# A change to a kernel

A Trainium2 kernel in raw Bass. Each change is traced through the code before it is run; then its result is given, and at the end why.

## The inputs

The reference program's inputs, by name, type and shape:

~~~text
dense_ctx: float32 [1024, 16]
ids: int32 [1024, 39]
tbl_0: float32 [1250, 16]
tbl_1: float32 [12500, 16]
tbl_2: float32 [125000, 16]
tbl_3: float32 [1000, 16]
tbl_4: float32 [125000, 16]
tbl_5: float32 [1250, 16]
tbl_6: float32 [125000, 16]
tbl_7: float32 [1250, 16]
tbl_8: float32 [125000, 16]
tbl_9: float32 [1000, 16]
tbl_10: float32 [125000, 16]
tbl_11: float32 [1250, 16]
tbl_12: float32 [125000, 16]
tbl_13: float32 [125000, 16]
tbl_14: float32 [1250, 16]
tbl_15: float32 [1250, 16]
tbl_16: float32 [125000, 16]
tbl_17: float32 [1000, 16]
tbl_18: float32 [125000, 16]
tbl_19: float32 [1000, 16]
tbl_20: float32 [12500, 16]
tbl_21: float32 [1000, 16]
tbl_22: float32 [1000, 16]
tbl_23: float32 [125000, 16]
tbl_24: float32 [1250, 16]
tbl_25: float32 [125000, 16]
tbl_26: float32 [125000, 16]
tbl_27: float32 [12500, 16]
tbl_28: float32 [1250, 16]
tbl_29: float32 [1000, 16]
tbl_30: float32 [1250, 16]
tbl_31: float32 [125000, 16]
tbl_32: float32 [125000, 16]
tbl_33: float32 [1250, 16]
tbl_34: float32 [1250, 16]
tbl_35: float32 [1000, 16]
tbl_36: float32 [12500, 16]
tbl_37: float32 [12500, 16]
tbl_38: float32 [1250, 16]
W_top1: float32 [208, 512]
b_top1: float32 [512]
W_top2: float32 [512, 256]
b_top2: float32 [256]
W_top3: float32 [256, 1]
L0_rec_W0: float32 [1521, 128]
L0_rec_W1: float32 [2496, 128]
~~~

## The kernel

This version passes the check below. Lines that stand in the diff are not repeated here, as marked.

~~~python
from contextlib import ExitStack
import numpy as np
import concourse.bass as bass
from concourse import mybir
ALU = mybir.AluOpType
ACT = mybir.ActivationFunctionType
AX = mybir.AxisListType
F32 = mybir.dt.float32
F32R = mybir.dt.float32r
BF16 = mybir.dt.bfloat16
I32 = mybir.dt.int32
P = 128
BATCH, FIELDS, DIM, MAPS = 1024, 39, 16, 128
NEXT = MAPS // 2
DENSE, TOP1, TOP2 = 16, 512, 256
BLOCKS = BATCH // P
QUARTERS = 4
TILES = BLOCKS * QUARTERS
DT = DIM // QUARTERS
BANK = 512
COLS = DT * P
PAIR = 2
WIDE = PAIR * COLS
SHIFTS = FIELDS // 2 + 1
REP = 3
ROWS0 = REP * FIELDS
CH0 = -(-SHIFTS // REP)
CH1 = -(-FIELDS // 2)
PARTS = 3
# ... lines 30 to 65 stand in the diff
    for s in range(SHIFTS):
        for f in range(FIELDS):
            g = (f + s) % FIELDS
            a[s % REP * FIELDS + f, s // REP] = f * FIELDS + g
            if s:
                b[s % REP * FIELDS + f, s // REP] = g * FIELDS + f
    return a, b
def selections():
    sel = np.zeros((PARTS, FIELDS, SELS, P), np.float32)
    for s in range(SHIFTS):
        for f in range(FIELDS):
            for g in (f, (f + s) % FIELDS):
                sel[:, g, s // REP, s % REP * FIELDS + f] = 1
    for f in range(FIELDS):
        sel[:, f, CH0 + f // 2, f % 2 * NEXT:f % 2 * NEXT + NEXT] = 1
    return sel.reshape(PARTS * FIELDS, SELS, P)
def own_squares():
    fold = np.zeros((ROWS0, CH0, FIELDS), np.float32)
    for s in range(SHIFTS):
        for f in range(FIELDS):
            for g in {f, (f + s) % FIELDS}:
                fold[s % REP * FIELDS + f, s // REP, g] = -1 if s else 2
    return fold
def build(nc, ids, tables, sel_in, fold_in, w0a_in, w0b_in, w1_in, dense_in, top1_in, b1_in, top2_in, b2_in,
          top3_in, eye_in, out):
# ... lines 91 to 124 stand in the diff
        def sem(name):
# ... lines 126 to 131 stand in the diff
        hid = sb("hid", [P, RING, COLS])
        maps = sb("maps", [P, 2, QUARTERS, COLS])
        squares = sb("squares", [P, NSQ, WIDE])
        products = sb("products", [P, NKEPT, WIDE])
        zh = sb("zh", [P, NBUF, WIDE], F32R)
        zl = sb("zl", [P, NBUF, WIDE], F32R)
        wh = sb("wh", [P, SELS, MAPS], F32R)
        wl = sb("wl", [P, SELS, MAPS], F32R)
# ... lines 140 to 160 stand in the diff
        ids_loaded = sem("ids_loaded")
        w_loaded = sem("w_loaded")
        sel_loaded = sem("sel_loaded")
        top_loaded = sem("top_loaded")
# ... lines 165 to 170 stand in the diff
        filled = sem("filled")
        copied = sem("copied")
        squared = sem("squared")
        multiplied = sem("multiplied")
        rounded = sem("rounded")
        low_v = sem("low_v")
        low_p = sem("low_p")
        summed = sem("summed")
        hid_ready = sem("hid_ready")
        direct_ready = sem("direct_ready")
# ... lines 181 to 229 stand in the diff
        def _(pool):
            def gather(f):
                pool.indirect_dma_start(rows[:, f * DIM:(f + 1) * DIM], None, tables[f],
                                        bass.IndirectOffsetOnAxis(ap=ids_now[:, f:f + 1], axis=0)).then_inc(gathered, 16)
            def gather_share(tables_, n, of):
                k = len(tables_)
                for f in tables_[k * n // of:k * (n + 1) // of]:
                    gather(f)
            def slots_of(e, i):
                if e < 0:
                    return
                b, at = place_of(e)
                start = GATHER_FIRST if e >= head else per_block - head
                if at == start and b + 2 < BLOCKS:
                    pool.wait_ge(ids_loaded, 16 * (b + 3) + i * 16)
                    pool.wait_ge(split, 4 * (b + 1) + 2 + i * 4)
                s = e - LOW_LAG
                if kind_of(s) == "0":
                    pool.wait_ge(squared, through("steps0", s, i))
# ... lines 249 to 255 stand in the diff
                if at >= start and b + 2 < BLOCKS:
                    gather_share(range(FIRST_TABLES), at - start, per_block - start)
                if at < GATHER_REST and 0 <= b < BLOCKS - 1:
                    gather_share(range(FIRST_TABLES, FIELDS), at, GATHER_REST)
            pool.wait_ge(ids_loaded, 16)
            for f in range(FIELDS):
                gather(f)
            timeline(pool, slots_of)
        @block.vector
        def _(dve):
            rows_df = rows[:].rearrange("p (f d) -> p d f", d=DIM)
            def split_rows(n, b, i):
                if n == 0:
# ... lines 269 to 274 stand in the diff
                if n == 1:
                    ins = dve.tensor_tensor(rest[:], rows_df, parts[:, :, 0, :], ALU.subtract)
                if n == 2:
                    ins = dve.tensor_copy(parts[:, :, 1, :], rest[:])
                if n == 3:
# ... lines 280 to 312 stand in the diff
                for c in range(BLOCKS):
                    if last["0", QUARTERS * c + QUARTERS - 1] + SUM_LAG == e:
                        sum_dims(0, feat_d, NEXT, c, i, direct_ready, direct_feats)
                    if last["1", QUARTERS * c + QUARTERS - 1] + SUM_LAG == e:
                        sum_dims(1, feat_c, 0, c, i, cur_ready, cur_feats)
            dve.memset(feat_d[0:NEXT, :], 0.0).then_inc(setup_v, 1)
            w0h = wh[0:ROWS0, 0:CH0, :].rearrange("p c m -> p (c m)")
            w0l = wl[0:ROWS0, 0:CH0, :].rearrange("p c m -> p (c m)")
            w1h = wh[:, CH0:SELS, :].rearrange("p c m -> p (c m)")
            w1l = wl[:, CH0:SELS, :].rearrange("p c m -> p (c m)")
            dve.wait_ge(w_loaded, 64)
            dve.tensor_tensor(stage_w0a, stage_w0a, stage_w0b, ALU.add).then_inc(setup_v, 1)
# ... lines 325 to 332 stand in the diff
            dve.tensor_copy(w0h, stage_w0a)
            dve.tensor_copy(w1h, stage_w1).then_inc(setup_v, 1)
            dve.wait_ge(setup_v, 5)
            dve.tensor_tensor(w0l, stage_w0a, w0h.bitcast(F32), ALU.subtract)
            dve.tensor_tensor(w1l, stage_w1, w1h.bitcast(F32), ALU.subtract).then_inc(w_ready, 1)
# ... lines 338 to 368 stand in the diff
                act.wait_ge(summed, through("steps", last["0", tile], i))
                act.activation(hid[0:NEXT, tile % RING, :], a[0:NEXT], ACT.Relu)
                act.activation(hid[NEXT:P, tile % RING, :], a[0:NEXT], ACT.Relu).then_inc(hid_ready, 1)
                if tile >= QUARTERS and tile % QUARTERS == 0:
                    act.wait_ge(direct_feats, tile // QUARTERS + i)
                act.activation(maps[NEXT:P, 0, tile % QUARTERS, :], a[NEXT:P], ACT.Relu).then_inc(direct_ready, 1)
            def relu1(tile, i):
                act.wait_ge(summed, through("steps", last["1", tile], i))
# ... lines 377 to 385 stand in the diff
                    copy_out(e, i)
                for tile in range(TILES):
                    if last["0", tile] + RELU_LAG == e:
                        relu0(tile, i)
# ... lines 390 to 434 stand in the diff
            def product(e, i, low):
# ... lines 436 to 448 stand in the diff
                    ins.then_inc(summed, 1)
                    return
                if c == 0 and kind == "0" and tile == 2:
# ... lines 452 to 458 stand in the diff
                else:
                    pe.wait_ge(rounded, through("steps1", e, i))
                for n in chunks:
                    for w_ in (wh, wl):
# ... lines 463 to 473 stand in the diff
                ins = pe.matmul(acc[0][0:FIELDS, 0:MAPS], fold[:, c, :], stage_w0a[:, c * MAPS:(c + 1) * MAPS],
                                start=(c == 0), stop=(c == CH0 - 1))
# ... lines 476 to 504 stand in the diff
    nc = bacc.Bacc("TRN2", target_bir_lowering=False, num_devices=1)
    arrays = {}
    def given(name, a):
        a = np.ascontiguousarray(a)
        arrays[name] = a
        return nc.dram_tensor(name, a.shape, mybir.dt.from_np(a.dtype), kind="ExternalInput").ap()
    def rows_of(w, index):
        w = np.concatenate([w, np.zeros((1, w.shape[1]), w.dtype)])
        return w[index].reshape(index.shape[0], -1)
    w0 = np.asarray(inputs["L0_rec_W0"])
    w1 = np.asarray(inputs["L0_rec_W1"])
    a, b = pairs()
    w1_at = np.arange(CH1)[None, :] * P + np.arange(P)[:, None]
    w1_at[w1_at >= FIELDS * NEXT] = -1
    t1 = np.asarray(inputs["W_top1"])
    top1 = np.zeros((P, 2, TOP1), t1.dtype)
    top1[:, 0] = t1[NEXT:NEXT + MAPS]
    top1[NEXT:, 1] = t1[0:NEXT]
    top1[0:DENSE, 1] = t1[NEXT + MAPS:]
    args = [
        given("ids_dram", np.asarray(inputs["ids"]).reshape(BLOCKS, P, FIELDS)),
        [given(f"tbl_{f}_dram", np.asarray(inputs[f"tbl_{f}"])) for f in range(FIELDS)],
        given("sel_dram", selections().reshape(PARTS * FIELDS, SELS * P)),
        given("fold_dram", own_squares()),
# ... lines 529 to 535 stand in the diff
        given("b2_dram", np.asarray(inputs["b_top2"]).reshape(-1, P).T),
        given("top3_dram", np.asarray(inputs["W_top3"]).reshape(-1, P).T),
        given("eye_dram", np.eye(P, dtype=np.float32)),
        nc.dram_tensor("y_dram", (1, BATCH), F32, kind="ExternalOutput").ap(),
    ]
    build(nc, *args)
    r = run_bass_kernel_spmd(nc, [arrays], core_ids=[0])
    return r.results[0]["y_dram"].reshape(BATCH, 1)
~~~

## The check

Each version is built for the chip and then run in the instruction-level simulator with its race detector on. The run must end, and the outputs must be finite and agree with the reference within bounds. A version can fail by a data race, a semaphore race, a deadlock, NaN or inf, wrong values, a read of memory that it has not written, or a refusal by the build. The simulator fills memory that was never written with NaN and refuses most reads of bytes that still belong to an earlier tile.

## Change 1, to the kernel above

~~~diff
--- before.py
+++ after.py
@@ -30,36 +30,52 @@
 SELS = CH0 + CH1
 STEPS0 = -(-CH0 // PAIR)
 STEPS1 = CH1 // PAIR
-TILE_EVENTS = "110" * STEPS0 + "1T1"
-AHEAD = {"1": 0, "0": 2, "T": 3}
-POOL_LOW = (0,)
+BLOCK_EVENTS = ("1D0110110110DT1", "1D01101M10110DT1", "1D01N10110110DT1", "1DY0110110110DT1")
+AHEAD = {"1": 0, "P": 0, "D": 0, "0": 2, "T": 3}
+LAYER1 = "1PD"
+TOWER = "MNY"
 RING = 4
 LOOK = 3
 PE_LOW_LAG = 1
 HEAD_EVENTS = [("T", 0), ("T", 1)] + [("0", 0)] * STEPS0 + [("0", 1)] * STEPS0 + [("T", 2)] + [("-", None)] * 4
+TAIL_EVENTS = [("-", None)] * 6 + [(k, BLOCKS - 1) for k in TOWER]
 SLOTS = 3
 NBUF = 7
 NSQ = 4
-NKEPT = 2
+NKEPT = 4
+STORE_LAG = 2
+LEAD = 4
 LOW_LAG = 1
 RELU_LAG = 3
 SUM_LAG = RELU_LAG + 2
-GATHER_FIRST, FIRST_TABLES = 21, 29
+GATHER_FIRST, FIRST_TABLES = 21, 30
 GATHER_REST = 13
 SPLIT_AT = 16
 def plan():
     events, done = [], {}
-    def add(kind, tile):
-        if tile is None or tile < TILES:
-            n = done.get((kind, tile), 0)
-            done[kind, tile] = n + 1
-            events.append((kind, tile, PAIR * n))
+    def add(kind, at):
+        if kind in AHEAD and at >= TILES:
+            return
+        if kind in TOWER and at < 0:
+            kind = "-"
+        layer = "1" if kind in LAYER1 else kind
+        n = done.get((layer, at), 0)
+        done[layer, at] = n + 1
+        events.append((kind, at, PAIR * n))
     for kind, tile in HEAD_EVENTS:
         add(kind, tile)
     for t in range(TILES):
-        for kind in TILE_EVENTS:
-            add(kind, t + AHEAD[kind])
+        for kind in BLOCK_EVENTS[t % QUARTERS]:
+            add(kind, t // QUARTERS - 1 if kind in TOWER else t + AHEAD[kind])
+    for kind, b in TAIL_EVENTS:
+        add(kind, b)
     return events
+def spread_steps():
+    found = set()
+    for kinds in BLOCK_EVENTS:
+        steps = [k for k in kinds if k in LAYER1]
+        found |= {n for n, k in enumerate(steps) if k == "D"}
+    return sorted(found)
 def pairs():
     a = -np.ones((ROWS0, CH0), np.int64)
     b = -np.ones((ROWS0, CH0), np.int64)
@@ -91,34 +107,40 @@
     events = plan()
     n_ev = len(events)
     head = len(HEAD_EVENTS)
-    per_tile = len(TILE_EVENTS)
-    per_block = QUARTERS * per_tile
-    tile_at = [head + per_tile * t for t in range(TILES - max(AHEAD.values()))]
+    per_block = sum(map(len, BLOCK_EVENTS))
+    block_at = [head + per_block * b for b in range(BLOCKS)]
     KR = PARTS * FIELDS
-    counted = {"fills": "T01p", "steps": "01p", "copies": "T", "steps0": "0", "steps1": "1p",
-               "kept": "p", "low_v": "1", "low_p": "0p"}
-    def by_pool(e):
-        return events[e][0] == "0" or (events[e][0] == "1" and e >= head and
-                                       (e - head) % per_tile in POOL_LOW and (e - head) // per_tile < len(tile_at))
+    SPREAD = spread_steps()
+    FIELDS_STEP = 2 * PAIR
+    NF = FIELDS_STEP * len(SPREAD)
+    counted = {"fills": "T01P" + TOWER, "slots": "T01PMN", "steps": "01PD", "copies": "T", "steps0": "0",
+               "steps1": LAYER1, "kept": "PD", "low_v": "1", "low_p": "0PD"}
     upto = {}
     for name, kinds in counted.items():
         n, upto[name] = 0, []
-        for e, (kind, _, _) in enumerate(events):
-            n += ("p" if kind == "1" and by_pool(e) else kind) in kinds
+        for kind, _, _ in events:
+            n += kind in kinds
             upto[name].append(n)
-    a_block = {name: to[tile_at[2 * QUARTERS]] - to[tile_at[QUARTERS]] for name, to in upto.items()}
+    a_block = {name: to[block_at[2]] - to[block_at[1]] for name, to in upto.items()}
+    assert not (a_block["slots"] % SLOTS or a_block["steps"] % NBUF or a_block["steps0"] % NSQ or a_block["kept"] % NKEPT)
     def through(name, e, i):
         return upto[name][e] + i * a_block[name]
     first, last = {}, {}
     for e, (kind, tile, c) in enumerate(events):
-        first.setdefault((kind, tile), e)
-        last[kind, tile] = e
+        layer = "1" if kind in LAYER1 else kind
+        first.setdefault((layer, tile), e)
+        last[layer, tile] = e
     def buf(e):
         return (upto["steps"][e] - 1) % NBUF
     def sq(e):
         return (upto["steps0"][e] - 1) % NSQ
     def kept(e):
         return (upto["kept"][e] - 1) % NKEPT
+    def slot_of(e):
+        return slot[(upto["slots"][e] - 1) % SLOTS]
+    def user_before(e, name, back):
+        n = upto[name][e] - back
+        return None if n < 1 else upto[name].index(n)
     with ExitStack() as ctx:
         def sb(name, shape, dt=F32):
             return ctx.enter_context(nc.sbuf_tensor(name, shape, dt))
@@ -126,6 +148,8 @@
             return ctx.enter_context(nc.semaphore(name))
         ids_now = sb("ids_now", [P, FIELDS], I32)
         rows = sb("rows", [P, FIELDS * DIM])
+        rows_kept = sb("rows_kept", [P, DIM, NF])
+        xrows = sb("xrows", [NF, RING, COLS])
         rest = sb("rest", [P, DIM, FIELDS])
         parts = sb("parts", [P, DIM, PARTS, FIELDS], BF16)
         xparts = sb("xparts", [KR, RING, COLS], BF16)
@@ -140,21 +164,22 @@
         sel = sb("sel", [KR, SELS, P], BF16)
         fold = sb("fold", [ROWS0, CH0, FIELDS])
         eye = sb("eye", [P, P], BF16)
-        feat_c = sb("feat_c", [P, BATCH])
-        feat_d = sb("feat_d", [P, BATCH])
+        eye_f = sb("eye_f", [P, P])
+        feat_c = sb("feat_c", [P, P])
+        feat_d = sb("feat_d", [P, P])
+        act1 = sb("act1", [P, TOP1 // P, P])
+        act2 = sb("act2", [P, TOP2 // P, P])
         top1 = sb("top1", [P, 2, TOP1])
         top2 = sb("top2", [P, TOP1 // P, TOP2])
         top3 = sb("top3", [P, TOP2 // P])
         b1 = sb("b1", [P, TOP1 // P])
         b2 = sb("b2", [P, TOP2 // P])
         y_row = sb("y_row", [1, BATCH])
-        stage_sel = sb("stage_sel", [KR, SELS * P])
+        x_dram = nc.dram_tensor("x_dram", (RING, 2, NF // 2, COLS), F32, kind="Internal").ap()
+        stage_sel = maps[:].rearrange("p a q c -> p (a q c)")[0:KR, 0:SELS * P]
         stage_w1 = squares[:].rearrange("p a c -> p (a c)")[:, 0:CH1 * MAPS]
         stage_w0a = squares[:].rearrange("p a c -> p (a c)")[0:ROWS0, CH1 * MAPS:SELS * MAPS]
-        stage_w0b = maps[:].rearrange("p a q c -> p (a q c)")[0:ROWS0, 0:CH0 * MAPS]
-        stage_eye = maps[:].rearrange("p a q c -> p (a q c)")[:, CH0 * MAPS:CH0 * MAPS + P]
-        act1 = squares[:].rearrange("p a c -> p (a c)").rearrange("p (m n) -> p m n", m=TOP1 // P)
-        act2 = maps[:].rearrange("p a q c -> p (a q c)")[:, 0:TOP2 // P * BATCH].rearrange("p (m n) -> p m n", m=TOP2 // P)
+        stage_w0b = products[:, 0, 0:CH0 * MAPS][0:ROWS0]
         psum = ctx.enter_context(nc.psum_tensor("psum", [P, 8, BANK], F32))
         slot = [psum[:, PAIR * s:PAIR * s + PAIR, :] for s in range(SLOTS)]
         acc = [psum[:, SLOTS * PAIR + s, :] for s in range(2)]
@@ -165,6 +190,9 @@
         gathered = sem("gathered")
         split = sem("split")
         setup_v = sem("setup_v")
+        spread = [sem(f"spread{n}") for n in range(NKEPT)]
+        x_stored = sem("x_stored")
+        dense_loaded = sem("dense_loaded")
         folded = sem("folded")
         w_ready = sem("w_ready")
         sel_ready = sem("sel_ready")
@@ -181,49 +209,84 @@
         cur_ready = sem("cur_ready")
         direct_feats = sem("direct_feats")
         cur_feats = sem("cur_feats")
-        top1_mm = sem("top1_mm")
         top1_act = sem("top1_act")
-        top2_mm = sem("top2_mm")
         top2_act = sem("top2_act")
-        top3_mm = sem("top3_mm")
         y_ready = sem("y_ready")
         stored = sem("stored")
         block = ctx.enter_context(nc.Block())
         loop_from, loop_to = 1, BLOCKS - 2
         def timeline(engine, slots_of):
-            for e in range(-LOOK, tile_at[QUARTERS * loop_from]):
+            for e in range(-max(LOOK, LEAD), block_at[loop_from]):
                 slots_of(e, 0)
             with engine.Fori(0, loop_to - loop_from) as i:
-                for e in range(tile_at[QUARTERS * loop_from], tile_at[QUARTERS * (loop_from + 1)]):
+                for e in range(block_at[loop_from], block_at[loop_from + 1]):
                     slots_of(e, i)
-            for e in range(tile_at[QUARTERS * loop_to], n_ev + SUM_LAG + 4):
+            for e in range(block_at[loop_to], n_ev + SUM_LAG):
                 slots_of(e, 0)
+        def wait_low(engine, e, i):
+            if events[e][0] == "1":
+                engine.wait_ge(low_v, through("low_v", e, i))
+            else:
+                engine.wait_ge(low_p, through("low_p", e, i))
+        def spreads(e):
+            return sum(events[x][0] == "D" and kept(x) == kept(e) for x in range(e + 1))
         def kind_of(e):
             return events[e][0] if 0 <= e < n_ev else None
         def place_of(e):
             return (e - head) // per_block, (e - head) % per_block
         @block.sync
         def _(sp):
-            def load_ids(b):
-                sp.dma_start(ids_now[:], ids[b]).then_inc(ids_loaded, 16)
-            load_ids(0)
+            def spread_x(e, i):
+                _, tile, c = events[e]
+                sp.wait_ge(x_stored, 16 * (tile + 1) + i * (16 * QUARTERS))
+                was = user_before(e, "kept", NKEPT)
+                if was is not None:
+                    wait_low(sp, was, i)
+                row = FIELDS_STEP * SPREAD.index(c // PAIR)
+                for half in range(2):
+                    src = x_dram[tile % RING, half, row // 2:row // 2 + PAIR, :]
+                    sp.dma_start(products[half * NEXT:half * NEXT + NEXT, kept(e), :].rearrange("p (n c) -> p n c", n=PAIR),
+                                 src.partition_broadcast(NEXT)).then_inc(spread[kept(e)], 16)
+            def store_x(e, i):
+                tile = events[e][1]
+                sp.wait_ge(copied, through("copies", e, i))
+                sp.dma_start(x_dram[tile % RING].rearrange("h n c -> (h n) c"), xrows[:, tile % RING, :]).then_inc(x_stored, 16)
+            def load_ids(b, i):
+                src = ids[b] if isinstance(i, int) else ids[bass.ds(b + i, 1)].rearrange("a p f -> (a p) f")
+                sp.dma_start(ids_now[:], src).then_inc(ids_loaded, 16)
+            def load_dense(b, i):
+                src = dense_in[b] if isinstance(i, int) else dense_in[bass.ds(b + i, 1)].rearrange("a d n -> (a d) n")
+                sp.dma_start(feat_d[0:DENSE, :], src).then_inc(dense_loaded, 16)
+            def slots_of(e, i):
+                b, at = place_of(e)
+                if kind_of(e + LEAD) == "D":
+                    spread_x(e + LEAD, i)
+                if kind_of(e - STORE_LAG) == "T":
+                    store_x(e - STORE_LAG, i)
+                if e >= head and at == GATHER_FIRST - 3 and b + 2 < BLOCKS:
+                    sp.wait_ge(gathered, (b + 2) * (16 * FIELDS) + i * (16 * FIELDS))
+                    load_ids(b + 2, i)
+                if kind_of(e - 1) == "M" and events[e - 1][1] + 1 < BLOCKS:
+                    sp.wait_ge(filled, through("fills", e - 1, i))
+                    load_dense(events[e - 1][1] + 1, i)
+            load_ids(0, 0)
             sp.dma_start(stage_w0a, w0a_in).then_inc(w_loaded, 16)
             sp.dma_start(stage_w0b, w0b_in).then_inc(w_loaded, 16)
             sp.dma_start(fold[:], fold_in).then_inc(w_loaded, 16)
             sp.dma_start(stage_w1, w1_in).then_inc(w_loaded, 16)
-            sp.dma_start(stage_sel[:], sel_in).then_inc(sel_loaded, 16)
-            sp.dma_start(stage_eye, eye_in).then_inc(sel_loaded, 16)
+            sp.dma_start(stage_sel, sel_in).then_inc(sel_loaded, 16)
+            sp.dma_start(eye_f[:], eye_in).then_inc(sel_loaded, 16)
             sp.dma_start(top1[:], top1_in).then_inc(top_loaded, 16)
             sp.dma_start(top2[:], top2_in).then_inc(top_loaded, 16)
             sp.dma_start(top3[:], top3_in).then_inc(top_loaded, 16)
             sp.dma_start(b1[:], b1_in).then_inc(top_loaded, 16)
             sp.dma_start(b2[:], b2_in).then_inc(top_loaded, 16)
             sp.wait_ge(setup_v, 1)
-            sp.dma_start(feat_d[0:DENSE, :], dense_in).then_inc(top_loaded, 16)
-            with sp.Fori(1, BLOCKS) as b:
-                sp.wait_ge(gathered, b * (16 * FIELDS))
-                sp.dma_start(ids_now[:], ids[bass.ds(b, 1)].rearrange("a p f -> (a p) f")).then_inc(ids_loaded, 16)
-            sp.wait_ge(y_ready, 2)
+            load_dense(0, 0)
+            sp.wait_ge(gathered, 16 * FIELDS)
+            load_ids(1, 0)
+            timeline(sp, slots_of)
+            sp.wait_ge(y_ready, BLOCKS)
             sp.dma_start(out, y_row[:]).then_inc(stored, 16)
             sp.wait_ge(stored, 16)
         @block.gpsimd
@@ -249,7 +312,7 @@
                     k, q, w = buf(s), sq(s), COLS * min(PAIR, CH0 - events[s][2])
                     pool.tensor_tensor(zl[0:ROWS0, k, 0:w], squares[0:ROWS0, q, 0:w],
                                        zh[0:ROWS0, k, 0:w].bitcast(F32), ALU.subtract).then_inc(low_p, 1)
-                if kind_of(s) == "1" and by_pool(s):
+                if kind_of(s) in ("P", "D"):
                     pool.wait_ge(rounded, through("steps1", s, i))
                     pool.tensor_tensor(zl[:, buf(s), :], products[:, kept(s), :], zh[:, buf(s), :].bitcast(F32),
                                        ALU.subtract).then_inc(low_p, 1)
@@ -269,6 +332,10 @@
                     dve.wait_ge(gathered, 16 * FIELDS * (b + 1) + i * (16 * FIELDS))
                     if b > 0:
                         dve.wait_ge(filled, through("fills", first["T", QUARTERS * b - 1], i))
+                    for k, step in enumerate(SPREAD):
+                        to = rows_kept[:].rearrange("p d (h n) -> p d n h", h=2)[:, :, k * PAIR:(k + 1) * PAIR, :]
+                        src = rows_df[:, :, step * FIELDS_STEP:(step + 1) * FIELDS_STEP]
+                        dve.tensor_copy(to, src.rearrange("p d (n h) -> p d n h", h=2))
                     ins = dve.tensor_copy(parts[:, :, 0, :], rows_df)
                 else:
                     dve.wait_ge(split, 4 * b + n + i * 4)
@@ -280,33 +347,37 @@
                     ins = dve.tensor_tensor(parts[:, :, 2, :], rest[:], parts[:, :, 1, :], ALU.subtract)
                 ins.then_inc(split, 1)
             def multiply(e, i):
-                _, tile, c = events[e]
+                kind, tile, c = events[e]
                 if c == 0:
                     dve.wait_ge(hid_ready, tile + 1 + i * QUARTERS)
-                dve.wait_ge(filled, through("fills", e, i))
-                s = to = slot[e % SLOTS]
-                if by_pool(e):
-                    to = products[:, kept(e), :].rearrange("p (a b) -> p a b", a=PAIR)
-                    if upto["kept"][e] > NKEPT:
-                        was = max(x for x in range(e) if upto["kept"][x] == upto["kept"][e] - NKEPT and by_pool(x)
-                                  and events[x][0] == "1")
-                        dve.wait_ge(low_p, through("low_p", was, i))
-                dve.tensor_tensor(to, s, hid[:, tile % RING:tile % RING + 1, :].to_broadcast([P, PAIR, COLS]),
+                to = products[:, kept(e), :].rearrange("p (a b) -> p a b", a=PAIR)
+                if kind == "D":
+                    src = to
+                    dve.wait_ge(spread[kept(e)], 32 * spreads(e) + i * (32 * a_block["kept"] // NKEPT))
+                else:
+                    src = slot_of(e)
+                    dve.wait_ge(filled, through("fills", e, i))
+                    if kind == "1":
+                        to = src
+                    elif user_before(e, "kept", NKEPT) is not None:
+                        wait_low(dve, user_before(e, "kept", NKEPT), i)
+                dve.tensor_tensor(to, src, hid[:, tile % RING:tile % RING + 1, :].to_broadcast([P, PAIR, COLS]),
                                   ALU.mult).then_inc(multiplied, 1)
             def low(e, i):
                 dve.wait_ge(rounded, through("steps1", e, i))
-                dve.tensor_tensor(zl[:, buf(e), :], slot[e % SLOTS].rearrange("p a b -> p (a b)"),
+                dve.tensor_tensor(zl[:, buf(e), :], slot_of(e).rearrange("p a b -> p (a b)"),
                                   zh[:, buf(e), :].bitcast(F32), ALU.subtract).then_inc(low_v, 1)
             def sum_dims(which, feat, lo, b, i, ready, feats):
                 dve.wait_ge(ready, QUARTERS * (b + 1) + i * QUARTERS)
-                to = feat[lo:P, b * P:b * P + P] if isinstance(i, int) else feat[lo:P, bass.ds(b * P + i * P, P)]
-                dve.tensor_reduce(to, maps[lo:P, which].rearrange("p q (d b) -> p b (q d)", d=DT),
+                if b > 0:
+                    dve.wait_ge(filled, through("fills", first["M", b - 1], i))
+                dve.tensor_reduce(feat[lo:P, :], maps[lo:P, which].rearrange("p q (d b) -> p b (q d)", d=DT),
                                   AX.X, ALU.add).then_inc(feats, 1)
             def slots_of(e, i):
                 b, at = place_of(e)
-                if kind_of(e) == "1":
+                if kind_of(e) in ("1", "P", "D"):
                     multiply(e, i)
-                if kind_of(e - LOW_LAG) == "1" and not by_pool(e - LOW_LAG):
+                if kind_of(e - LOW_LAG) == "1":
                     low(e - LOW_LAG, i)
                 if e >= head and b + 1 < BLOCKS and SPLIT_AT <= at < SPLIT_AT + 4:
                     split_rows(at - SPLIT_AT, b + 1, i)
@@ -325,8 +396,8 @@
             dve.wait_ge(setup_v, 2)
             dve.tensor_scalar(stage_w0a, stage_w0a, 0.5, None, ALU.mult).then_inc(setup_v, 1)
             dve.wait_ge(sel_loaded, 32)
-            dve.tensor_copy(sel[:].rearrange("p s m -> p (s m)"), stage_sel[:])
-            dve.tensor_copy(eye[:], stage_eye).then_inc(sel_ready, 1)
+            dve.tensor_copy(sel[:].rearrange("p s m -> p (s m)"), stage_sel)
+            dve.tensor_copy(eye[:], eye_f[:]).then_inc(sel_ready, 1)
             dve.wait_ge(folded, 1)
             dve.tensor_copy(stage_w0a[0:FIELDS, 0:MAPS], acc[0][0:FIELDS, 0:MAPS]).then_inc(setup_v, 1)
             dve.wait_ge(setup_v, 4)
@@ -338,31 +409,29 @@
             for n in range(4):
                 split_rows(n, 0, 0)
             timeline(dve, slots_of)
-            for n in range(2):
-                dve.wait_ge(top3_mm, n + 1)
-                dve.tensor_copy(y_row[:, n * BANK:(n + 1) * BANK], psum[0:1, 4 + n, :]).then_inc(y_ready, 1)
         @block.scalar
         def _(act):
             def copy_out(e, i):
                 act.wait_ge(filled, through("fills", e, i))
-                src = slot[e % SLOTS][0:KR, 0, :].bitcast(BF16)[:, 0:COLS]
-                act.copy(xparts[:, events[e][1] % RING, :], src).then_inc(copied, 1)
+                src = slot_of(e)[0:KR, 0, :].bitcast(BF16)[:, 0:COLS]
+                act.copy(xparts[:, events[e][1] % RING, :], src)
+                act.copy(xrows[:, events[e][1] % RING, :], slot_of(e)[0:NF, 1, :]).then_inc(copied, 1)
             def square(e, i):
                 act.wait_ge(filled, through("fills", e, i))
-                if upto["steps0"][e] > NSQ:
-                    was = max(x for x in range(e) if upto["steps0"][x] == upto["steps0"][e] - NSQ and events[x][0] == "0")
-                    act.wait_ge(low_p, through("low_p", was, i))
+                was = user_before(e, "steps0", NSQ)
+                if was is not None:
+                    wait_low(act, was, i)
                 if upto["steps"][e] > NBUF:
                     act.wait_ge(summed, through("steps", e, i) - NBUF)
                 n = min(PAIR, CH0 - events[e][2])
-                src = slot[e % SLOTS][0:ROWS0, 0:n, :].rearrange("p a b -> p (a b)")
+                src = slot_of(e)[0:ROWS0, 0:n, :].rearrange("p a b -> p (a b)")
                 act.activation(squares[0:ROWS0, sq(e), 0:n * COLS], src, ACT.Square)
                 act.activation(zh[0:ROWS0, buf(e), 0:n * COLS], src, ACT.Square).then_inc(squared, 1)
             def round_high(e, i):
                 act.wait_ge(multiplied, through("steps1", e, i))
                 if upto["steps"][e] > NBUF:
                     act.wait_ge(summed, through("steps", e, i) - NBUF)
-                src = products[:, kept(e), :] if by_pool(e) else slot[e % SLOTS].rearrange("p a b -> p (a b)")
+                src = slot_of(e).rearrange("p a b -> p (a b)") if kind_of(e) == "1" else products[:, kept(e), :]
                 act.copy(zh[:, buf(e), :], src).then_inc(rounded, 1)
             def relu0(tile, i):
                 a = acc[(tile + 1) % 2]
@@ -377,9 +446,25 @@
                 if tile >= QUARTERS and tile % QUARTERS == 0:
                     act.wait_ge(cur_feats, tile // QUARTERS + i)
                 act.activation(maps[:, 1, tile % QUARTERS, :], acc[tile % 2], ACT.Relu).then_inc(cur_ready, 1)
+            def tower(e, i):
+                kind, b, _ = events[e]
+                act.wait_ge(filled, through("fills", e, i))
+                if kind == "M":
+                    for m in range(TOP1 // P):
+                        ins = act.activation(act1[:, m, :], slot_of(e)[:, 0, m * P:(m + 1) * P], ACT.Relu, bias=b1[:, m:m + 1])
+                    ins.then_inc(top1_act, 1)
+                if kind == "N":
+                    for m in range(TOP2 // P):
+                        ins = act.activation(act2[:, m, :], slot_of(e)[:, 0, m * P:(m + 1) * P], ACT.Relu, bias=b2[:, m:m + 1])
+                    ins.then_inc(top2_act, 1)
+                if kind == "Y":
+                    to = y_row[:, b * P:(b + 1) * P] if isinstance(i, int) else y_row[:, bass.ds(b * P + i * P, P)]
+                    act.copy(to, slot_of(first["N", b])[0:1, 1, 0:P]).then_inc(y_ready, 1)
             def slots_of(e, i):
-                if kind_of(e) == "1":
+                if kind_of(e) in ("1", "P", "D"):
                     round_high(e, i)
+                if kind_of(e) in ("M", "N", "Y"):
+                    tower(e, i)
                 if kind_of(e) == "0":
                     square(e, i)
                 if kind_of(e) == "T":
@@ -390,45 +475,66 @@
                     if last["1", tile] + RELU_LAG == e:
                         relu1(tile, i)
             act.wait_ge(w_ready, 1)
+            act.wait_ge(top_loaded, 5 * 16)
             timeline(act, slots_of)
-            act.wait_ge(top_loaded, 6 * 16)
-            for n in range(2):
-                for m in range(TOP1 // P):
-                    act.wait_ge(top1_mm, n * (TOP1 // P) + m + 1)
-                    act.activation(act1[:, m, n * BANK:(n + 1) * BANK], psum[:, n * 4 + m, :], ACT.Relu,
-                                   bias=b1[:, m:m + 1]).then_inc(top1_act, 1)
-            for n in range(2):
-                for m in range(TOP2 // P):
-                    act.wait_ge(top2_mm, n * (TOP2 // P) + m + 1)
-                    act.activation(act2[:, m, n * BANK:(n + 1) * BANK], psum[:, n * 2 + m, :], ACT.Relu,
-                                   bias=b2[:, m:m + 1]).then_inc(top2_act, 1)
         @block.tensor
         def _(pe):
             def fill(e, i):
                 kind, tile, c = events[e]
-                uses = [x for x in range(e % SLOTS, e, SLOTS) if events[x][0] != "-"]
-                if uses:
-                    was = uses[-1]
-                    if events[was][0] == "T":
+                if kind == "Y":
+                    pe.wait_ge(top2_act, tile + 1 + i)
+                    for q in range(TOP2 // P):
+                        ins = pe.matmul(slot_of(first["N", tile])[0:1, 1, 0:P], top3[:, q:q + 1], act2[:, q, :],
+                                        start=(q == 0), stop=(q == TOP2 // P - 1))
+                    ins.then_inc(filled, 1)
+                    return
+                was = user_before(e, "slots", SLOTS)
+                if was is not None:
+                    of, b = events[was][:2]
+                    if of == "T":
                         pe.wait_ge(copied, through("copies", was, i))
-                    elif events[was][0] == "0":
+                    elif of == "0":
                         pe.wait_ge(squared, through("steps0", was, i))
-                    elif by_pool(was):
+                    elif of == "P":
                         pe.wait_ge(multiplied, through("steps1", was, i))
+                    elif of == "M":
+                        pe.wait_ge(top1_act, b + 1 + i)
+                    elif of == "N":
+                        pe.wait_ge(y_ready, b + 1 + i)
                     else:
                         pe.wait_ge(low_v, through("low_v", was, i))
-                to = slot[e % SLOTS]
+                to = slot_of(e)
+                if kind == "M":
+                    pe.wait_ge(dense_loaded, 16 * (tile + 1) + i * 16)
+                    pe.wait_ge(direct_feats, tile + 1 + i)
+                    pe.wait_ge(cur_feats, tile + 1 + i)
+                    for m in range(TOP1 // P):
+                        for q, f in enumerate((feat_c, feat_d)):
+                            ins = pe.matmul(to[:, 0, m * P:(m + 1) * P], top1[:, q, m * P:(m + 1) * P], f[:],
+                                            start=(q == 0), stop=(q == 1))
+                    ins.then_inc(filled, 1)
+                    return
+                if kind == "N":
+                    pe.wait_ge(top1_act, tile + 1 + i)
+                    for m in range(TOP2 // P):
+                        for q in range(TOP1 // P):
+                            ins = pe.matmul(to[:, 0, m * P:(m + 1) * P], top2[:, q, m * P:(m + 1) * P], act1[:, q, :],
+                                            start=(q == 0), stop=(q == TOP1 // P - 1))
+                    ins.then_inc(filled, 1)
+                    return
                 if kind == "T":
                     pe.wait_ge(split, 4 * (tile // QUARTERS) + 4 + i * 4)
                     flat = to[0:KR, 0, :].bitcast(BF16)
                     for d in range(DT):
                         src = parts[:, tile % QUARTERS * DT + d, :, :].rearrange("p r f -> p (r f)")
-                        ins = pe.transpose(flat[:, d * P:(d + 1) * P], src, eye[:])
+                        pe.transpose(flat[:, d * P:(d + 1) * P], src, eye[:])
+                    for d in range(DT):
+                        ins = pe.transpose(to[0:NF, 1, d * P:(d + 1) * P], rows_kept[:, tile % QUARTERS * DT + d, :], eye_f[:])
                     ins.then_inc(filled, 1)
                     return
                 if kind == "0" and c == 0:
                     pe.wait_ge(copied, through("copies", first["T", tile], i))
-                m, s, end = (P, CH0 + c, SELS) if kind == "1" else (ROWS0, c, CH0)
+                m, s, end = (ROWS0, c, CH0) if kind == "0" else (P, CH0 + c, SELS)
                 for n in range(min(PAIR, end - s)):
                     ins = pe.matmul(to[0:m, n, :], sel[:, s + n, 0:m], xparts[:, tile % RING, :], start=True, stop=True)
                 ins.then_inc(filled, 1)
@@ -436,13 +542,10 @@
                 kind, tile, c = events[e]
                 k = buf(e)
                 r, w, end = (ROWS0, c, CH0) if kind == "0" else (P, CH0 + c, SELS)
-                a = acc[(tile + 1 - int(kind)) % 2]
+                a = acc[(tile + 1) % 2] if kind == "0" else acc[tile % 2]
                 chunks = range(min(PAIR, end - w))
                 if low:
-                    if by_pool(e):
-                        pe.wait_ge(low_p, through("low_p", e, i))
-                    else:
-                        pe.wait_ge(low_v, through("low_v", e, i))
+                    wait_low(pe, e, i)
                     for n in chunks:
                         ins = pe.matmul(a, wh[0:r, w + n, :], zl[0:r, k, n * COLS:(n + 1) * COLS],
                                         start=False, stop=(w + n == end - 1))
@@ -452,7 +555,7 @@
                     pe.wait_ge(direct_ready, 1)
                 if c == 0 and kind == "0" and tile >= 3:
                     pe.wait_ge(cur_ready, tile - 2 + i * QUARTERS)
-                if c == 0 and kind == "1":
+                if c == 0 and kind in LAYER1:
                     pe.wait_ge(direct_ready, min(tile + 2, TILES) + i * QUARTERS)
                 if kind == "0":
                     pe.wait_ge(squared, through("steps0", e, i))
@@ -463,11 +566,11 @@
                         pe.matmul(a, w_[0:r, w + n, :], zh[0:r, k, n * COLS:(n + 1) * COLS],
                                   start=(c == 0 and n == 0 and w_ is wh), stop=False)
             def slots_of(e, i):
-                if kind_of(e) in ("0", "1"):
+                if kind_of(e) in ("0", "1", "P", "D"):
                     product(e, i, low=False)
-                if kind_of(e + LOOK) in ("T", "0", "1"):
+                if kind_of(e + LOOK) in ("T", "0", "1", "P", "M", "N", "Y"):
                     fill(e + LOOK, i)
-                if kind_of(e - PE_LOW_LAG) in ("0", "1"):
+                if kind_of(e - PE_LOW_LAG) in ("0", "1", "P", "D"):
                     product(e - PE_LOW_LAG, i, low=True)
             pe.wait_ge(setup_v, 3)
             for c in range(CH0):
@@ -476,29 +579,8 @@
             ins.then_inc(folded, 1)
             pe.wait_ge(sel_ready, 1)
             pe.wait_ge(w_ready, 1)
+            pe.wait_ge(top_loaded, 5 * 16)
             timeline(pe, slots_of)
-            pe.wait_ge(top_loaded, 6 * 16)
-            pe.wait_ge(direct_feats, BLOCKS)
-            pe.wait_ge(cur_feats, BLOCKS)
-            for n in range(2):
-                for m in range(TOP1 // P):
-                    for q, f in enumerate((feat_c, feat_d)):
-                        ins = pe.matmul(psum[:, n * 4 + m, :], top1[:, q, m * P:(m + 1) * P],
-                                        f[:, n * BANK:(n + 1) * BANK], start=(q == 0), stop=(q == 1))
-                    ins.then_inc(top1_mm, 1)
-            for n in range(2):
-                pe.wait_ge(top1_act, (n + 1) * (TOP1 // P))
-                for m in range(TOP2 // P):
-                    for q in range(TOP1 // P):
-                        ins = pe.matmul(psum[:, n * 2 + m, :], top2[:, q, m * P:(m + 1) * P],
-                                        act1[:, q, n * BANK:(n + 1) * BANK], start=(q == 0), stop=(q == TOP1 // P - 1))
-                    ins.then_inc(top2_mm, 1)
-            for n in range(2):
-                pe.wait_ge(top2_act, (n + 1) * (TOP2 // P))
-                for q in range(TOP2 // P):
-                    ins = pe.matmul(psum[0:1, 4 + n, :], top3[:, q:q + 1], act2[:, q, n * BANK:(n + 1) * BANK],
-                                    start=(q == 0), stop=(q == TOP2 // P - 1))
-                ins.then_inc(top3_mm, 1)
 def kernel(**inputs):
     import concourse.bacc as bacc
     from concourse.bass_utils import run_bass_kernel_spmd
@@ -529,7 +611,7 @@
         given("w0a_dram", rows_of(w0, a)),
         given("w0b_dram", rows_of(w0, b)),
         given("w1_dram", rows_of(w1, w1_at)),
-        given("dense_dram", np.asarray(inputs["dense_ctx"]).T),
+        given("dense_dram", np.asarray(inputs["dense_ctx"]).reshape(BLOCKS, P, DENSE).transpose(0, 2, 1)),
         given("top1_dram", top1),
         given("b1_dram", np.asarray(inputs["b_top1"]).reshape(-1, P).T),
         given("top2_dram", np.asarray(inputs["W_top2"]).reshape(-1, P, TOP2).transpose(1, 0, 2)),
~~~

### Trace

1. The diff in order, one line each.
 - Constants: `BLOCK_EVENTS` replaces `TILE_EVENTS`; kinds D, P, M, N, Y appear; `NKEPT` becomes 4; `STORE_LAG` and `LEAD` are new.
 - `plan()` and `spread_steps()`: event order, tile or block index, step number.
 - Counters: `slots`, `steps`, `kept` and others; `slot_of` and `user_before` index the three PSUM slots.
 - Buffers: `rows_kept`, `xrows`, `x_dram`, `eye_f`, per-block `feat_c`/`feat_d`, own `act1`/`act2`; `stage_sel` moves onto `maps`, `stage_w0b` onto `products`.
 - Semaphores: `spread[0..3]`, `x_stored`, `dense_loaded`; the `top*_mm` semaphores go.
 - SP: joins the timeline with `spread_x`, `store_x`, `load_ids`, `load_dense`.
 - Pool: the low-part condition becomes P or D.
 - DVE: fills `rows_kept`; `multiply`, `sum_dims` change waits; the final `y_row` copy goes.
 - ACT: copies `xrows`; `tower` does M, N, Y; the final top layers go.
 - PE: `fill` gains M, N, Y and an fp32 transpose; the tail loops go.
 - Host: `dense_dram` becomes block by block.

2. Counts. `SHIFTS` is 20, `CH0` 7, `CH1` 20, so `STEPS0` is 4 and `STEPS1` 10. Row 0, `1D0110110110DT1`, has 15 events: eight `1`, two D, four `0`, one T. The other rows have 16, so `per_block` is 63. Layer-1 steps are ten per row and D falls on steps 1 and 8, so `SPREAD` is [1, 8] and `NF` is 8. Per block, `slots` is 4 + 16 + 32 + 2 = 54, `steps` 56, `steps0` 16, `kept` 8. The new assertion holds: 54 % 3, 56 % 7, 16 % 4 and 8 % 4 are all 0.

3. Is the field order right through the DRAM round trip? `rows_kept` places field 4*step + 2n + h at (h, 2k + n), k being the step's index in `SPREAD`. `xrows` keeps that on its 8 partitions and `x_dram[tile % RING]` is viewed as `(h n) c`. For step 8 the index is 1, `row` is 4, and `row // 2` reads n = 2 and 3. Chunk c + n with c = 16 selects fields 32 + 2n + h, with h choosing the 64-partition half. The values agree.

4. Do the moved stages get overwritten early? `stage_sel` needs 27 * 128 = 3456 of the 4096 elements in `maps`, on 117 partitions. ACT first writes `maps` after PE work, and PE passes `pe.wait_ge(sel_ready, 1)`, whose increment follows the DVE copy of `sel`. `stage_w0b` sits in `products[:, 0]`; the first spread into it needs `x_stored`, hence `copied`, hence a PE fill issued after `w_ready`. That closes it.

5. Is `rows_kept` overwritten before PE transposes it? `split_rows` for block b waits on the fill of `first["T", QUARTERS * b - 1]`. For b = 1 that is T of tile 3, at position 13 of block 0, while the split is at position 16. The `filled` increment sits on the last fp32 transpose, and the Trainium skill's TensorE page says matmuls, a transpose being one, complete in program order. Closed.

6. SP's gather handshake. `load_ids(b + 2)` at position 18 waits for all gathers through block b + 1; the last of those are issued at positions below 13 of block b. Pool asks for `16 * (b + 3)` at position 21. No cycle arises here.

7. Can `x_stored` be met by the wrong store? T of tiles 0 and 1 are events 0 and 1, so SP issues their stores at 2 and 3, each after only a `copied` wait. The first D is event 16; its spread at slot 12 waits for `x_stored >= 16` with both stores possibly in flight. The DMA page of the Trainium skill says completion is not FIFO per issuing engine, and that two DMAs sharing one semaphore can meet such a wait early. No printed wait separates the two stores. This is a possible semaphore race; whether the detector treats one queue's increments as ordered is not printed.

8. `spread[kept]`: both halves add 16 each, and the wait is for the sum, `32 * spreads(e)`, plus 64 per loop trip (two uses of each buffer per block). The next use of a buffer waits for its low part. This one holds.

9. The tower and the PSUM slots. N writes bank 0 of its slot; Y writes bank 1 of the same slot through `slot_of(first["N", tile])`, and Y is not in `slots`. The next user of N's slot takes the branch `of == "N"`: `pe.wait_ge(y_ready, b + 1 + i)`. Which fill is that?
 Row 2 is `1D01N10110110DT1`. Its indices are 0 `1`, 1 D, 2 `0`, 3 `1`, 4 N, 5 `1`, 6 `0`, 7 `1`. If N has slot count n, indices 5, 6 and 7 have n+1, n+2 and n+3. `user_before(e, "slots", 3)` at index 7 therefore returns N.

10. Where is Y issued? Row 3 is `1DY0110110110DT1`, so Y is 14 events after N and 11 after index 7 of row 2. PE issues each fill `LOOK` = 3 slots ahead, in event order, from a single `timeline`. The fill for index 7 is therefore issued at row 2 index 4, and the fill for Y only at row 2 index 15. No branch of `fill` jumps ahead.

11. Numbers on the first tower. In block 0 the index `t // QUARTERS - 1` is -1, so `add` turns M, N and Y into `-`: no hang there. In block 1 at i = 0, M, N and Y have b = 0. The fill of index 7 in row 2 waits for `y_ready >= 1`. Only `tower` on ACT increments `y_ready`, for kind Y, after `act.wait_ge(filled, through("fills", e, i))` with Y's own count. That count includes the fill of index 7 and Y's own fill, both behind the blocked PE wait. `y_ready` is still 0, since no earlier Y exists.

12. Could something break the cycle? The old tail that incremented `y_ready` from DVE is removed, and the printed code has no other increment. PE cannot pass its wait, so `filled` stops below Y's count and ACT stops in turn. DVE, Pool and SP then run out of satisfied waits. The final tail, M, N, Y with no slot user after N, would be safe, but the loop's first trip is reached earlier.

13. Remaining places. M's release waits on `top1_act`, incremented by ACT once M's own fill is done, with no later PE work needed. `feat_c` is reused after `filled` of M from the block before. Both close.

14. Weighing. The slot wait of step 9 forms a cycle on every schedule: PE waits for Y's result before issuing Y's matmul, in block 1. The shared `x_stored` count comes earlier in the run but is only a possible race, dependent on how the detector models one queue. The forecast is a hang at the first tower, with a semaphore race as the alternative.

Verdict before the run: it deadlocks (chance of passing: 3 in 100).

### Result

The version failed with a semaphore race.

~~~text
SemaphoreRace: SP (I-73) waits for semaphore $111 x_stored >= 16, which can be met by SP (I-69) (incremented it to 16) and also by SP (I-71) (incremented it to 32): on hardware the wait may pass after either.
~~~

## Trying a fix

Step 7: I-69 and I-71 are the stores of tiles 0 and 1, I-73 the first spread's wait for 16. A repair needs one `x_stored` semaphore per ring place. Steps 9 to 12 give a second fault behind it, mended too: while `Y` writes into `N`'s slot, it must precede the third slot user after `N`.

~~~diff
--- before.py
+++ after.py
@@ -31,5 +31,5 @@
 STEPS0 = -(-CH0 // PAIR)
 STEPS1 = CH1 // PAIR
-BLOCK_EVENTS = ("1D0110110110DT1", "1D01101M10110DT1", "1D01N10110110DT1", "1DY0110110110DT1")
+BLOCK_EVENTS = ("1D0110110110DT1", "1D01101M10110DT1", "1D01N1Y0110110DT1", "1D0110110110DT1")
 AHEAD = {"1": 0, "P": 0, "D": 0, "0": 2, "T": 3}
 LAYER1 = "1PD"
@@ -192,5 +192,5 @@
         setup_v = sem("setup_v")
         spread = [sem(f"spread{n}") for n in range(NKEPT)]
-        x_stored = sem("x_stored")
+        x_stored = [sem(f"x_stored{n}") for n in range(RING)]
         dense_loaded = sem("dense_loaded")
         folded = sem("folded")
@@ -239,5 +239,5 @@
             def spread_x(e, i):
                 _, tile, c = events[e]
-                sp.wait_ge(x_stored, 16 * (tile + 1) + i * (16 * QUARTERS))
+                sp.wait_ge(x_stored[tile % RING], 16 * (tile // RING + 1) + i * (16 * QUARTERS // RING))
                 was = user_before(e, "kept", NKEPT)
                 if was is not None:
@@ -251,5 +251,5 @@
                 tile = events[e][1]
                 sp.wait_ge(copied, through("copies", e, i))
-                sp.dma_start(x_dram[tile % RING].rearrange("h n c -> (h n) c"), xrows[:, tile % RING, :]).then_inc(x_stored, 16)
+                sp.dma_start(x_dram[tile % RING].rearrange("h n c -> (h n) c"), xrows[:, tile % RING, :]).then_inc(x_stored[tile % RING], 16)
             def load_ids(b, i):
                 src = ids[b] if isinstance(i, int) else ids[bass.ds(b + i, 1)].rearrange("a p f -> (a p) f")
~~~

Tile t + 4's store follows both spread waits of tile t in SP order, so each `x_stored` count has one source. `Y` now stands two events after `N`: its fill needs only `top2_act`, and the slot's next user is two events later. `per_block` stays 63, `slots` 54, and `D` stays at steps 1 and 8. The risk is a fault in the new transpose, DRAM or tower code that neither failure has yet let show. Chance of passing: 80 in 100.

The patched version passed the check.

The run confirms that both edits together pass the check; the version was not run on a chip. No run tested the `x_stored` edit alone, so the hang rests on the code. The forecast's "neither failure" is false: one failure was run. The sentence "A repair needs one `x_stored` semaphore per ring place" is too strict, since ordering the stores would also cure the race. The per-place `x_stored` cures the race and keeps stores overlapped; one semaphore with `store_x` waiting for the previous store would give that up. Moving `Y` gives up the events between `N`'s activations and `Y`'s fill.

## Why change 1 failed

The deciding rule is on the Trainium skill's DMA page: DMAs on one issuing engine do not complete in FIFO order, and the increments of two in flight on one semaphore can together meet a wait meant for the first alone. The message names such a pair of increments for the wait for 16. Before the change there was no `x_dram` and no store into it to wait for.

On a chip `spread_x` could then read `x_dram` before tile 0's rows land. That is harm, though not run.

The trace in hindsight. Step 7 found the reported race, and its event numbers are right. It then left open "whether the detector treats one queue's increments as ordered", and step 14 ranked it "only a possible race". The DMA rule it had just cited settles that: one issuing engine gives no completion order, and no wait separates the two stores. The pair is met at slot 12, before the loop begins, so it had to rank first.

The second fault, steps 9 to 12, recounts correctly from the code. Its rule is that an engine must not wait, before issuing a fill, for a result that needs a fill later in its own queue. The hang was not run, since the race stopped the version earlier. In the patched version the fill of `Y` is issued before the fill that waits for `y_ready`.

To carry over. When a change has DMAs add to one shared semaphore, check for each wait whether a later DMA can already be in flight; if nothing orders its increment after the wait, or after the increments that the wait counts, treat the race as certain and rank faults by where the run meets them.
